# Issuing the attention layers' output stores from the scalar engine's DMA queue instead of the sync engine's

A Trainium2 kernel in raw Bass, reviewed for correctness before it was run.

## The reference

~~~python
import numpy as np
import jax
import jax.numpy as jnp
def _softmax(x, axis=-1):
    return jax.nn.softmax(x, axis=axis)
def _gelu(x):
    return jax.nn.gelu(x, approximate=True)
def _silu(x):
    return jax.nn.silu(x)
def _sigmoid(x):
    return jax.nn.sigmoid(x)
def _layernorm(x, axis=-1, eps=1e-05):
    m = jnp.mean(x, axis=axis, keepdims=True)
    v = jnp.var(x, axis=axis, keepdims=True)
    return (x - m) / jnp.sqrt(v + eps)
def _scatter_add(tgt, idx, src, axis=0):
    return tgt.at[idx].add(src)
def _segment_sum(src, seg, n):
    return jax.ops.segment_sum(src, seg, n)
kernel_name = 'mk_adj_resnorm_d4_adj_r2_b6daa0'
def setup_inputs(seed: int=0):
    np.random.seed(seed)
    _w = jnp.asarray
    def _rec_inputs():
        import jax
        import jax.numpy as jnp
        _gk = jax.random.key(seed)
        x = -0.0005963 + 1.001 * jax.random.normal(jax.random.fold_in(_gk, 1), (32, 256, 384), jnp.float32)
        _a = jax.random.bernoulli(jax.random.fold_in(_gk, 2), 0.015625, (32, 256, 256))
        _a = jnp.logical_or(_a, jnp.swapaxes(_a, -1, -2))
        _a = jnp.logical_or(_a, jnp.eye(256, dtype=bool))
        adj = _a
        return (x, adj)
    x, adj = _rec_inputs()
    def _L0_gnn_setup():
        import jax, jax.numpy as jnp
        import numpy as np
        ATT_HEAD = 12
        IN_DIM = 384
        OUT_DIM = IN_DIM // ATT_HEAD
        LEAKY_ALPHA = 0.2
        B, N = (8, 256)
        key = jax.random.key(seed)
        ks = jax.random.split(key, 8)
        feat_in = jax.random.normal(ks[0], (B, N, IN_DIM), dtype=jnp.float32)
        adj = jax.random.randint(ks[1], (B, N, N), 0, 2) > 0
        lim_W = float(np.sqrt(6.0 / (IN_DIM + OUT_DIM)))
        W = jax.random.uniform(ks[2], (ATT_HEAD, IN_DIM, OUT_DIM), minval=-lim_W, maxval=lim_W, dtype=jnp.float32)
        b = jnp.zeros((OUT_DIM,), dtype=jnp.float32)
        lim_w = float(np.sqrt(6.0 / (OUT_DIM + 1)))
        w_src = jax.random.uniform(ks[3], (ATT_HEAD, OUT_DIM, 1), minval=-lim_w, maxval=lim_w, dtype=jnp.float32)
        w_dst = jax.random.uniform(ks[4], (ATT_HEAD, OUT_DIM, 1), minval=-lim_w, maxval=lim_w, dtype=jnp.float32)
        std_H = float(np.sqrt(2.0 / (IN_DIM + IN_DIM)))
        H_w = jax.random.normal(ks[5], (IN_DIM, IN_DIM), dtype=jnp.float32) * std_H
        H_b = jax.random.normal(ks[6], (IN_DIM,), dtype=jnp.float32) * 0.01
        return {'feat_in': feat_in, 'adj': adj, 'W': W, 'b': b, 'w_src': w_src, 'w_dst': w_dst, 'H_w': H_w, 'H_b': H_b}
    _L0_gnn_all = _L0_gnn_setup()
    _L0_gnn_in = {k: v for k, v in _L0_gnn_all.items() if k in ('W', 'b', 'w_src', 'w_dst', 'H_w', 'H_b')}
    del _L0_gnn_all
    def _L1_gnn_setup():
        import jax, jax.numpy as jnp
        import numpy as np
        B, S, H = (4, 1024, 384)
        NUM_HEADS = 6
        HEAD_SIZE = H // NUM_HEADS
        NEG = -9000000000000000.0
        def _heads(x):
            b, s, _ = x.shape
            return x.reshape(b, s, NUM_HEADS, HEAD_SIZE).transpose(0, 2, 1, 3)
        key = jax.random.key(seed)
        ks = jax.random.split(key, 10)
        seq_inputs = jax.random.normal(ks[0], (B, S, H), dtype=jnp.float32)
        gm = jax.random.randint(ks[1], (B, S, S), 0, 2) > 0
        graph_mask = gm | jnp.eye(S, dtype=bool)[None]
        sc = 1.0 / np.sqrt(H)
        Wq = jax.random.normal(ks[2], (H, H), dtype=jnp.float32) * sc
        bq = jnp.zeros((H,), dtype=jnp.float32)
        Wk = jax.random.normal(ks[3], (H, H), dtype=jnp.float32) * sc
        bk = jnp.zeros((H,), dtype=jnp.float32)
        Wv = jax.random.normal(ks[4], (H, H), dtype=jnp.float32) * sc
        bv = jnp.zeros((H,), dtype=jnp.float32)
        Wf = jax.random.normal(ks[5], (H, H), dtype=jnp.float32) * sc
        bf = jnp.zeros((H,), dtype=jnp.float32)
        return {'seq_inputs': seq_inputs, 'Wq': Wq, 'bq': bq, 'Wk': Wk, 'bk': bk, 'Wv': Wv, 'bv': bv, 'Wf': Wf, 'bf': bf, 'graph_mask': graph_mask}
    _L1_gnn_all = _L1_gnn_setup()
    _L1_gnn_in = {k: v for k, v in _L1_gnn_all.items() if k in ('Wq', 'bq', 'Wk', 'bk', 'Wv', 'bv', 'Wf', 'bf')}
    del _L1_gnn_all
    def _L2_gnn_setup():
        import jax, jax.numpy as jnp
        import numpy as np
        B, S, H = (4, 1024, 384)
        NUM_HEADS = 6
        HEAD_SIZE = H // NUM_HEADS
        NEG = -9000000000000000.0
        def _heads(x):
            b, s, _ = x.shape
            return x.reshape(b, s, NUM_HEADS, HEAD_SIZE).transpose(0, 2, 1, 3)
        key = jax.random.key(seed)
        ks = jax.random.split(key, 10)
        seq_inputs = jax.random.normal(ks[0], (B, S, H), dtype=jnp.float32)
        gm = jax.random.randint(ks[1], (B, S, S), 0, 2) > 0
        graph_mask = gm | jnp.eye(S, dtype=bool)[None]
        sc = 1.0 / np.sqrt(H)
        Wq = jax.random.normal(ks[2], (H, H), dtype=jnp.float32) * sc
        bq = jnp.zeros((H,), dtype=jnp.float32)
        Wk = jax.random.normal(ks[3], (H, H), dtype=jnp.float32) * sc
        bk = jnp.zeros((H,), dtype=jnp.float32)
        Wv = jax.random.normal(ks[4], (H, H), dtype=jnp.float32) * sc
        bv = jnp.zeros((H,), dtype=jnp.float32)
        Wf = jax.random.normal(ks[5], (H, H), dtype=jnp.float32) * sc
        bf = jnp.zeros((H,), dtype=jnp.float32)
        return {'seq_inputs': seq_inputs, 'Wq': Wq, 'bq': bq, 'Wk': Wk, 'bk': bk, 'Wv': Wv, 'bv': bv, 'Wf': Wf, 'bf': bf, 'graph_mask': graph_mask}
    _L2_gnn_all = _L2_gnn_setup()
    _L2_gnn_in = {k: v for k, v in _L2_gnn_all.items() if k in ('Wq', 'bq', 'Wk', 'bk', 'Wv', 'bv', 'Wf', 'bf')}
    del _L2_gnn_all
    def _L3_gnn_setup():
        import jax, jax.numpy as jnp
        import numpy as np
        B, S, H = (4, 1024, 384)
        NUM_HEADS = 6
        HEAD_SIZE = H // NUM_HEADS
        NEG = -9000000000000000.0
        def _heads(x):
            b, s, _ = x.shape
            return x.reshape(b, s, NUM_HEADS, HEAD_SIZE).transpose(0, 2, 1, 3)
        key = jax.random.key(seed)
        ks = jax.random.split(key, 10)
        seq_inputs = jax.random.normal(ks[0], (B, S, H), dtype=jnp.float32)
        gm = jax.random.randint(ks[1], (B, S, S), 0, 2) > 0
        graph_mask = gm | jnp.eye(S, dtype=bool)[None]
        sc = 1.0 / np.sqrt(H)
        Wq = jax.random.normal(ks[2], (H, H), dtype=jnp.float32) * sc
        bq = jnp.zeros((H,), dtype=jnp.float32)
        Wk = jax.random.normal(ks[3], (H, H), dtype=jnp.float32) * sc
        bk = jnp.zeros((H,), dtype=jnp.float32)
        Wv = jax.random.normal(ks[4], (H, H), dtype=jnp.float32) * sc
        bv = jnp.zeros((H,), dtype=jnp.float32)
        Wf = jax.random.normal(ks[5], (H, H), dtype=jnp.float32) * sc
        bf = jnp.zeros((H,), dtype=jnp.float32)
        return {'seq_inputs': seq_inputs, 'Wq': Wq, 'bq': bq, 'Wk': Wk, 'bk': bk, 'Wv': Wv, 'bv': bv, 'Wf': Wf, 'bf': bf, 'graph_mask': graph_mask}
    _L3_gnn_all = _L3_gnn_setup()
    _L3_gnn_in = {k: v for k, v in _L3_gnn_all.items() if k in ('Wq', 'bq', 'Wk', 'bk', 'Wv', 'bv', 'Wf', 'bf')}
    del _L3_gnn_all
    return {'x': x, 'adj': adj, 'L0_gnn_W': _L0_gnn_in['W'], 'L0_gnn_b': _L0_gnn_in['b'], 'L0_gnn_w_src': _L0_gnn_in['w_src'], 'L0_gnn_w_dst': _L0_gnn_in['w_dst'], 'L0_gnn_H_w': _L0_gnn_in['H_w'], 'L0_gnn_H_b': _L0_gnn_in['H_b'], 'L1_gnn_Wq': _L1_gnn_in['Wq'], 'L1_gnn_bq': _L1_gnn_in['bq'], 'L1_gnn_Wk': _L1_gnn_in['Wk'], 'L1_gnn_bk': _L1_gnn_in['bk'], 'L1_gnn_Wv': _L1_gnn_in['Wv'], 'L1_gnn_bv': _L1_gnn_in['bv'], 'L1_gnn_Wf': _L1_gnn_in['Wf'], 'L1_gnn_bf': _L1_gnn_in['bf'], 'L2_gnn_Wq': _L2_gnn_in['Wq'], 'L2_gnn_bq': _L2_gnn_in['bq'], 'L2_gnn_Wk': _L2_gnn_in['Wk'], 'L2_gnn_bk': _L2_gnn_in['bk'], 'L2_gnn_Wv': _L2_gnn_in['Wv'], 'L2_gnn_bv': _L2_gnn_in['bv'], 'L2_gnn_Wf': _L2_gnn_in['Wf'], 'L2_gnn_bf': _L2_gnn_in['bf'], 'L3_gnn_Wq': _L3_gnn_in['Wq'], 'L3_gnn_bq': _L3_gnn_in['bq'], 'L3_gnn_Wk': _L3_gnn_in['Wk'], 'L3_gnn_bk': _L3_gnn_in['bk'], 'L3_gnn_Wv': _L3_gnn_in['Wv'], 'L3_gnn_bv': _L3_gnn_in['bv'], 'L3_gnn_Wf': _L3_gnn_in['Wf'], 'L3_gnn_bf': _L3_gnn_in['bf']}
def reference(x, adj, L0_gnn_W, L0_gnn_b, L0_gnn_w_src, L0_gnn_w_dst, L0_gnn_H_w, L0_gnn_H_b, L1_gnn_Wq, L1_gnn_bq, L1_gnn_Wk, L1_gnn_bk, L1_gnn_Wv, L1_gnn_bv, L1_gnn_Wf, L1_gnn_bf, L2_gnn_Wq, L2_gnn_bq, L2_gnn_Wk, L2_gnn_bk, L2_gnn_Wv, L2_gnn_bv, L2_gnn_Wf, L2_gnn_bf, L3_gnn_Wq, L3_gnn_bq, L3_gnn_Wk, L3_gnn_bk, L3_gnn_Wv, L3_gnn_bv, L3_gnn_Wf, L3_gnn_bf):
    import jax
    import jax.numpy as jnp
    def _L0_gnn_ref(feat_in, adj, W, b, w_src, w_dst, H_w, H_b):
        import jax, jax.numpy as jnp
        import numpy as np
        ATT_HEAD = 12
        IN_DIM = 384
        OUT_DIM = IN_DIM // ATT_HEAD
        LEAKY_ALPHA = 0.2
        B, N = (8, 256)
        h = jnp.einsum('bnd,ade->bane', feat_in, W)
        th = jnp.tanh(h)
        attn_src = jnp.einsum('bane,aeo->bano', th, w_src)
        attn_dst = jnp.einsum('bane,aeo->bano', th, w_dst)
        attn = attn_src + jnp.swapaxes(attn_dst, 2, 3)
        attn = jnp.where(attn >= 0, attn, LEAKY_ALPHA * attn)
        mask = ~adj[:, None, :, :]
        attn = jnp.where(mask, jnp.float32(-999.0), attn)
        attn = jax.nn.softmax(attn, axis=-1)
        feat_out = jnp.einsum('banm,bame->bane', attn, h) + b
        feat_out = jnp.swapaxes(feat_out, 1, 2).reshape(feat_in.shape[0], feat_in.shape[1], -1)
        feat_out = jax.nn.elu(feat_out)
        gate = jax.nn.sigmoid(feat_in @ H_w.T + H_b)
        return gate * feat_out + (1.0 - gate) * feat_in
    def _L1_gnn_ref(seq_inputs, Wq, bq, Wk, bk, Wv, bv, Wf, bf, graph_mask):
        import jax, jax.numpy as jnp
        import numpy as np
        B, S, H = (4, 1024, 384)
        NUM_HEADS = 6
        HEAD_SIZE = H // NUM_HEADS
        NEG = -9000000000000000.0
        def _heads(x):
            b, s, _ = x.shape
            return x.reshape(b, s, NUM_HEADS, HEAD_SIZE).transpose(0, 2, 1, 3)
        q = _heads(seq_inputs @ Wq + bq)
        k = _heads(seq_inputs @ Wk + bk)
        v = _heads(seq_inputs @ Wv + bv)
        scores = jnp.einsum('bhqd,bhkd->bhqk', q, k) / np.sqrt(HEAD_SIZE)
        bias = jnp.where(graph_mask, 0.0, NEG)[:, None]
        probs = jax.nn.softmax(scores + bias, axis=-1)
        ctx = jnp.einsum('bhqk,bhkd->bhqd', probs, v)
        ctx = ctx.transpose(0, 2, 1, 3).reshape(seq_inputs.shape[0], seq_inputs.shape[1], H)
        return ctx @ Wf + bf
    def _L2_gnn_ref(seq_inputs, Wq, bq, Wk, bk, Wv, bv, Wf, bf, graph_mask):
        import jax, jax.numpy as jnp
        import numpy as np
        B, S, H = (4, 1024, 384)
        NUM_HEADS = 6
        HEAD_SIZE = H // NUM_HEADS
        NEG = -9000000000000000.0
        def _heads(x):
            b, s, _ = x.shape
            return x.reshape(b, s, NUM_HEADS, HEAD_SIZE).transpose(0, 2, 1, 3)
        q = _heads(seq_inputs @ Wq + bq)
        k = _heads(seq_inputs @ Wk + bk)
        v = _heads(seq_inputs @ Wv + bv)
        scores = jnp.einsum('bhqd,bhkd->bhqk', q, k) / np.sqrt(HEAD_SIZE)
        bias = jnp.where(graph_mask, 0.0, NEG)[:, None]
        probs = jax.nn.softmax(scores + bias, axis=-1)
        ctx = jnp.einsum('bhqk,bhkd->bhqd', probs, v)
        ctx = ctx.transpose(0, 2, 1, 3).reshape(seq_inputs.shape[0], seq_inputs.shape[1], H)
        return ctx @ Wf + bf
    def _L3_gnn_ref(seq_inputs, Wq, bq, Wk, bk, Wv, bv, Wf, bf, graph_mask):
        import jax, jax.numpy as jnp
        import numpy as np
        B, S, H = (4, 1024, 384)
        NUM_HEADS = 6
        HEAD_SIZE = H // NUM_HEADS
        NEG = -9000000000000000.0
        def _heads(x):
            b, s, _ = x.shape
            return x.reshape(b, s, NUM_HEADS, HEAD_SIZE).transpose(0, 2, 1, 3)
        q = _heads(seq_inputs @ Wq + bq)
        k = _heads(seq_inputs @ Wk + bk)
        v = _heads(seq_inputs @ Wv + bv)
        scores = jnp.einsum('bhqd,bhkd->bhqk', q, k) / np.sqrt(HEAD_SIZE)
        bias = jnp.where(graph_mask, 0.0, NEG)[:, None]
        probs = jax.nn.softmax(scores + bias, axis=-1)
        ctx = jnp.einsum('bhqk,bhkd->bhqd', probs, v)
        ctx = ctx.transpose(0, 2, 1, 3).reshape(seq_inputs.shape[0], seq_inputs.shape[1], H)
        return ctx @ Wf + bf
    x = _layernorm(x + _L0_gnn_ref(x, adj, L0_gnn_W, L0_gnn_b, L0_gnn_w_src, L0_gnn_w_dst, L0_gnn_H_w, L0_gnn_H_b), axis=-1)
    x = _layernorm(x + _L1_gnn_ref(x, L1_gnn_Wq, L1_gnn_bq, L1_gnn_Wk, L1_gnn_bk, L1_gnn_Wv, L1_gnn_bv, L1_gnn_Wf, L1_gnn_bf, adj), axis=-1)
    x = _layernorm(x + _L2_gnn_ref(x, L2_gnn_Wq, L2_gnn_bq, L2_gnn_Wk, L2_gnn_bk, L2_gnn_Wv, L2_gnn_bv, L2_gnn_Wf, L2_gnn_bf, adj), axis=-1)
    x = _layernorm(x + _L3_gnn_ref(x, L3_gnn_Wq, L3_gnn_bq, L3_gnn_Wk, L3_gnn_bk, L3_gnn_Wv, L3_gnn_bv, L3_gnn_Wf, L3_gnn_bf, adj), axis=-1)
    return x
_drawn_inputs = setup_inputs
def setup_inputs(seed=0):
    import zlib
    import numpy as np
    out = dict(_drawn_inputs(seed))
    spreads = {'L0_gnn_b': (0.0, 0.1),
     'L1_gnn_bq': (0.0, 0.1),
     'L1_gnn_bk': (0.0, 2.0),
     'L1_gnn_bv': (0.0, 0.1),
     'L1_gnn_bf': (0.0, 0.1),
     'L2_gnn_bq': (0.0, 0.321),
     'L2_gnn_bk': (0.0, 2.0),
     'L2_gnn_bv': (0.0, 0.1),
     'L2_gnn_bf': (0.0, 0.1),
     'L3_gnn_bq': (0.0, 0.33),
     'L3_gnn_bk': (0.0, 2.0),
     'L3_gnn_bv': (0.0, 0.1),
     'L3_gnn_bf': (0.0, 0.1)}
    factors = {'L0_gnn_H_b': 24.541}
    for name, (base, spread) in spreads.items():
        noise = np.random.default_rng([zlib.crc32(name.encode()), seed]).standard_normal(out[name].shape)
        drawn = base * np.exp(spread * noise) if base else spread * noise
        out[name] = jnp.asarray(drawn.astype(out[name].dtype))
    for name, factor in factors.items():
        out[name] = (out[name] * factor).astype(out[name].dtype)
    return out
~~~

## The kernel before

This version passed the check below.

Parts that the change does not touch are left out, as marked.

~~~python
import concourse.bass as bass
from concourse import mybir
from contextlib import ExitStack
F32 = mybir.dt.float32
F32R = mybir.dt.float32r
BF16 = mybir.dt.bfloat16
U8 = mybir.dt.uint8
ALU = mybir.AluOpType
ACT = mybir.ActivationFunctionType
P = 128
B, N, D = 32, 256, 384
NT = N // P
DC = D // P
HALVES = B // 2
EPS = 1e-5
GAT_HEADS, GAT_DIM = 12, 32
HEADS, HEAD_DIM = 6, 64
LAYERS = 3
NEG = -9000000000000000.0
MASKED_GAT = -1e30
BIG = 3e38
START = 8
# ... lines 23 to 27 left out
def f32(ap):
    return ap.bitcast(F32)
def g_every_slot(eng, slot):
    slot((0, 0), (0, 1), None)
    for pair in range(HALVES - 1):
        slot((pair, 1), (pair + 1, 0), (pair, 0))
        slot((pair + 1, 0), (pair + 1, 1), (pair, 1))
def every_slot_of_all_layers(slot, behind=3):
    def sample(i):
        return divmod(i, 2) if 0 <= i < LAYERS * B else None
    for i in range(2, LAYERS * B + behind):
        slot(*(sample(i - k) for k in range(behind + 1)))
def layer_of(half):
    return half // HALVES
def held(eng, sem, value, passed):
    eng.wait_ge(sem, value)
    eng.sem_inc(passed, 1)
def product(pe, out, a, b, first=True, last=True):
    pe.matmul(out, a[1], b[0], start=first, stop=False)
    pe.matmul(out, a[0], b[1], start=False, stop=False)
    return pe.matmul(out, a[0], b[0], start=False, stop=last)
def network(nc, x, adj, gat_w, gat_sd, gat_b, gat_hb, att_w, att_b_col, att_b_row, ident_dram, sel_dram, y, turned_dram):
    g_STEPS = 9
    BLOCK = 32
    BLOCKS = P // BLOCK
    RUN = 2 * NT * NT * BLOCK
# ... lines 54 to 57 left out
    Q, K, V, O = range(4)
    with ExitStack() as ctx:
        def sb(name, shape, dt=F32, within=ctx):
            return within.enter_context(nc.sbuf_tensor(name, shape, dt))
        def sem(name):
            return ctx.enter_context(nc.semaphore(name))
# ... lines 64 to 74 left out
        rstd = sb("rstd", [P, NT])
        out_sb = [sb(f"out{p}", [P, NT, D]) for p in range(2)]
        bc, br = sb("bc", [P, LAYERS, 3, DC]), sb("br", [P, LAYERS, D])
        nmax = sb("nmax", [P, 2, HEADS, NT])
# ... lines 79 to 140 left out
        s_ps = [ctx.enter_context(nc.psum_tensor(f"s{i}", [P, NT, N], F32)) for i in range(2)]
        pt_ps = [ctx.enter_context(nc.psum_tensor(f"pt{i}", [P, NT, N], F32)) for i in range(2)]
        cx_ps = ctx.enter_context(nc.psum_tensor("cx", [P, 512], F32))
        pj_ps = [ctx.enter_context(nc.psum_tensor(f"pj{i}", [P, 512], F32)) for i in range(3)]
        cx_banks = [cx_ps[:, 0:N], pt_ps[0][:, 0, :], pt_ps[1][:, 0, :]]
        passed = sem("passed")
        g_x_loaded = [sem(f"g_x_loaded{p}") for p in range(2)]
        g_stored = [sem(f"g_stored{p}") for p in range(2)]
# ... lines 149 to 168 left out
        x_loaded = [sem(f"x_loaded{p}") for p in range(2)]
        stored = [sem(f"stored{p}") for p in range(2)]
        bias_loaded, w_loaded = sem("bias_loaded"), sem("w_loaded")
        w_part_loaded = [sem(f"w_part_loaded{p}") for p in range(2)]
# ... lines 173 to 185 left out
        ct_hi_done, ct_split = sem("ct_hi_done"), sem("ct_split")
        bn, aggr, var_eps, rstd_done, ln_done = sem("bn"), sem("aggr"), sem("var_eps"), sem("rstd_done"), sem("ln_done")
        g_X, g_H, g_TT, g_SD, g_G, g_LAST = 0, 2, 4, 6, 7, 8
        g_Z_GROUP = 2
# ... lines 190 to 205 left out
        def g_back_bank(half, t):
            return pj_ps[2 if half == HALVES - 1 else g_BACK_BANK[t]]
        X, QK = (0, 1), (2, 3, 4)
        HI_STEPS = len(X) + len(QK)
        CROSSING_BANKS = (dict(x0=0, x1=1, qk0=1, v0=0, qk1=1, v1=0, qk2=1), dict(x0=0, x1=1, qk0=0, qk1=1, qk2=0, v0=1))
        BANK_ORDER = ("x0", "v1", "x1", "back0", "back1", "qk0", "qk1", "qk2", "v0")
# ... lines 212 to 223 left out
        def fetches(half, u):
            return 16 * (half * 2 + u + 1) + START
        def tokens(pt):
            return pt.rearrange("p b (t q) -> p t b q", t=NT)
        PARTS = 4 * DC
        Q_LO, Q_HI, K_HI, K_LO = range(4)
        def pieces(layer, part):
            return 16 * ((layer - 1) * PARTS // 2 + part // 2 + 1) + START
        def weights_split(layer):
            return PARTS * (layer + 1)
        STACK_Q, STACK_K, STACK_K_LO = range(3)
        def split_slot(u, c):
            return split[(u + c) % 2]
        def moves_of(half, u, samples_back=0):
            return half * 64 + (u - samples_back) * 32 + 32 + START
        def scored(half, u, c):
            return at(HEADS, half, u, 2 * c + 2 - HEADS)
        def rows_of(s):
            return slice(s * HEAD_DIM, (s + 1) * HEAD_DIM)
        def samples(half, u):
            return y[bass.ds(half * 2 + u, 1), :, :].rearrange("o (t p) d -> p (o t) d", p=P)
        first, second = (0, 0), (0, 1)
        g_even, g_odd = (HALVES - 1, 0), (HALVES - 1, 1)
        end = LAYERS * HALVES - 1
        block = ctx.enter_context(nc.Block())
        @block.sync
        def _(sp):
            def g_load(half, u):
                s = half * 2 + u
                sp.dma_start(x_sb[u][:, :, :], x[bass.ds(s, 1), :, :].rearrange("o (t p) d -> p (o t) d", p=P)).then_inc(g_x_loaded[u], 16)
                sp.dma_start(adj_sb[u][:, :, :], adj[bass.ds(s, 1), :, :].rearrange("o (t p) d -> p (o t) d", p=P)).then_inc(g_x_loaded[u], 16)
            def g_store(half, u):
                held(sp, g_ln_done, at(NT, half, u, NT), passed)
                sp.dma_start(y[bass.ds(half * 2 + u, 1), :, :].rearrange("o (t p) d -> p (o t) d", p=P), out_sb[u][:, :, :]).then_inc(g_stored[u], 16)
            def load(pair, u):
                sp.dma_start(x_sb[u][:, :, :], samples(pair, u)).then_inc(x_loaded[u], 16)
                sp.dma_start(adj_sb[u][:, :, :], adj[bass.ds(pair * 2 + u, 1), :, :].rearrange("o (t p) d -> p (o t) d", p=P)).then_inc(x_loaded[u], 16)
            def store(half, u):
                held(sp, ln_done, at(NT, half, u, NT), passed)
                sp.dma_start(samples(half % HALVES, u), out_sb[u][:, :, :]).then_inc(stored[u], 16)
            def load_again(half, u):
                if half == LAYERS * HALVES - 1:
                    return
                pair = (half + 1) % HALVES
                held(sp, x_biased, at(1, half, u, 1), passed)
                if half < HALVES - 1:
                    sp.wait_ge(g_stored[u], 16 * (pair + 1) + START)
                load(pair, u)
            def load_part(new):
                layer, part = layer_of(new[0]) + 1, 2 * (new[0] % HALVES) + new[1] - 4
                if layer == LAYERS or not 0 <= part < PARTS:
                    return
                m, c = divmod(part, DC)
                if layer >= 2:
                    sp.wait_ge(back_made, at(NT, (layer - 1) * HALVES - 1, 1, NT))
                held(sp, w_part_loaded[part % 2], pieces(layer, part) - 16, passed)
                sp.dma_start(w_whole[layer % 2][:, m, c, :], att_w[layer, :, (m * DC + c) * D:(m * DC + c + 1) * D]).then_inc(w_part_loaded[part % 2], 16)
            def move(half, u, c):
                held(sp, pj_read, split_of(half, u, QK[c]), passed)
                held(sp, scores, scored(half, u, c), passed)
                for s in range(2):
                    sp.dma_start(f32(stack[rows_of(1 - s), c, s, STACK_Q:STACK_K + 1, :]), f32(split_slot(u, c)[rows_of(s), Q_LO:K_HI + 1:2, :])).then_inc(moved[c], 16)
            def lay(half, u, c):
                b = turn_buffer(u, c)
                held(sp, turned, turns(half, u, c), passed)
                sp.wait_ge(fetched[c], fetches(half, u) - 16)
                sp.dma_start(turned_dram[c].rearrange("b (r k) n -> (b r) (k n)", k=BLOCKS),
                             turned_sb[b][:, :, :].rearrange("p k n -> p (k n)")).then_inc(laid[b], 16)
            def fetch(half, u, c):
                sp.wait_ge(laid[turn_buffer(u, c)], landings(half, u, c))
                held(sp, contexts, at(DC, half, u, c + 1 - DC), passed)
                sp.dma_start(pt_sb[:, c, :, :], turned_dram[c].rearrange("b p n -> p b n")).then_inc(fetched[c], 16)
            def slot(new, cur, prev, old, stored):
                if prev:
                    lay(*prev, 1)
                if stored:
                    store(*stored)
                elif prev == first:
                    g_store(*g_odd)
                if cur:
                    move(*cur, 2)
                if prev:
                    fetch(*prev, 1)
                    lay(*prev, 2)
                if cur:
                    load_again(*cur)
                if prev:
                    fetch(*prev, 2)
                if new:
                    move(*new, 0)
                if cur:
                    lay(*cur, 0)
                if new:
                    move(*new, 1)
                    load_part(new)
                if cur:
                    fetch(*cur, 0)
            def crossing():
                for c in range(DC):
                    move(*first, c)
                load_again(*first)
                g_store(*g_even)
                move(*second, 0)
                lay(*first, 0)
                move(*second, 1)
                fetch(*first, 0)
            start(sp, *g_stored, *stored, *moved, *laid, *fetched, *w_part_loaded)
            g_load(0, 0)
            sp.dma_start(ident[:, :], ident_dram).then_inc(g_ident_loaded, 16)
            for m in range(2):
                sp.dma_start(g_w_stage[:, m], gat_w[:, m]).then_inc(g_w_loaded[m], 16)
            for tile, source in ((g_sel, sel_dram), (g_sd_stage, gat_sd), (g_hb_stage, gat_hb)):
                sp.dma_start(tile[:], source).then_inc(g_consts_loaded, 16)
            sp.dma_start(g_b_sb[:, :], gat_b.partition_broadcast(P)).then_inc(g_consts_loaded, 16)
            g_load(0, 1)
            for layer in range(LAYERS):
                sp.dma_start(bc[:, layer, :, :], att_b_col[layer:layer + 1, :, :].rearrange("o p n -> p (o n)").rearrange("p (m c) -> p m c", m=3)).then_inc(bias_loaded, 16)
                sp.dma_start(br[:, layer, :], att_b_row[layer:layer + 1, :].rearrange("o n -> (o n)").partition_broadcast(P)).then_inc(bias_loaded, 16)
            sp.dma_start(w_whole[0][:, :, :, :], att_w[bass.ds(0, 1), :, :].rearrange("o p n -> p (o n)").rearrange("p (m c n) -> p m c n", m=4, c=DC)).then_inc(w_loaded, 16)
            def g_load_again(half, u):
                held(sp, g_x_used, at(1, half, u, 1), passed)
                g_load(half + 1, u)
            g_load_again(0, 0)
            g_load_again(0, 1)
            g_store(0, 0)
            for i in range(HALVES - 2):
                g_load_again(i + 1, 0)
                g_store(i, 1)
                g_load_again(i + 1, 1)
                g_store(i + 1, 0)
            held(sp, g_x_used, at(1, *g_even, 1), passed)
            sp.wait_ge(g_stored[0], 16 + START)
            load(*first)
            g_store(HALVES - 2, 1)
            held(sp, g_x_used, at(1, *g_odd, 1), passed)
            sp.wait_ge(g_stored[1], 16 + START)
            load(*second)
            crossing()
            every_slot_of_all_layers(slot, behind=4)
            for u in range(2):
                sp.wait_ge(g_stored[u], 16 * HALVES + START)
                sp.wait_ge(stored[u], 16 * HALVES * LAYERS + START)
        @block.gpsimd
        def _(pool):
            start(pool, normed, mask_ready, x_biased, rstd_done, var_eps, ln_done, g_z_right_done, g_mask_ready, g_x_share, g_x_used, g_ctx_bias, g_summed, g_rstd_done, g_var_eps, g_ln_done)
            pool.memset(half_neg[:, :], -0.5).then_inc(half_ready, 1)
            def g_make_mask(half, u, prev):
                if prev:
                    pool.wait_ge(g_scores, at(GAT_HEADS, *prev, GAT_HEADS))
                held(pool, g_x_loaded[u], half * 32 + 32, passed)
                pool.tensor_scalar(g_mask[u][:, :, :], adj_sb[u][:, :, :], -1.0, -MASKED_GAT, ALU.add, ALU.mult).then_inc(g_mask_ready, 1)
            def g_spread_targets(half, u, prev):
                if prev:
                    pool.wait_ge(g_scores, at(GAT_HEADS, *prev, GAT_HEADS))
                held(pool, g_pj_read, g_reads(half, u, g_SD), passed)
                for h in range(0, GAT_HEADS, g_Z_GROUP):
                    heads = slice(h, h + g_Z_GROUP)
                    shape = [P, g_Z_GROUP, N]
                    pool.tensor_tensor(g_z_right[u][:, heads, :], f32(g_s_dst[u][:, :]).unsqueeze(1).to_broadcast(shape),
                                       g_sel[:, heads].unsqueeze(2).to_broadcast(shape), ALU.mult).then_inc(g_z_right_done, 1)
            def g_inverse_std(half, u, eps):
                held(pool, g_aggr, at(NT, half, u, NT), passed)
                pool.tensor_scalar(var[:, :], mv[:, :, 1], eps, None, ALU.add).then_inc(g_var_eps, 1)
                pool.wait_ge(g_var_eps, at(1, half, u, 1))
                pool.tensor_tensor(rstd[:, :], var[:, :], half_neg[:, :], ALU.pow).then_inc(g_rstd_done, 1)
            def g_add_bias(half, u):
                for t in range(NT):
                    pool.wait_ge(g_back_read, at(NT, half, u, t + 1))
                    last = pool.tensor_tensor(g_cx[:, t, :], g_cx[:, t, :], g_b_sb[:, :], ALU.add)
                last.then_inc(g_ctx_bias, 1)
            def g_total(half, u):
                held(pool, g_gated, at(1, half, u, 1), passed)
                pool.tensor_tensor(mix[:, :, :], mix[:, :, :], residual[u][:, :, :], ALU.add).then_inc(g_summed, 1)
            def g_share_of_x(half, u):
                pool.wait_ge(g_summed, at(1, half, u, -1))
                held(pool, g_gate_done, at(NT, half, u, NT), passed)
                pool.tensor_scalar(residual[u][:, :, :], g_gate[u][:, :, :], -1.0, 3.0, ALU.mult, ALU.add).then_inc(g_x_share, 1)
                pool.wait_ge(g_x_share, at(1, half, u, 1))
                pool.tensor_tensor(residual[u][:, :, :], residual[u][:, :, :], x_sb[u][:, :, :], ALU.mult).then_inc(g_x_used, 1)
            def g_layer_norm(half, u):
                pool.wait_ge(g_stored[u], half * 16 + START)
                held(pool, g_rstd_done, at(1, half, u, 1), passed)
                for t in range(NT):
                    pool.tensor_scalar(out_sb[u][:, t, :], mix[:, t, :], mv[:, t, 0:1], rstd[:, t:t + 1], ALU.subtract, ALU.mult).then_inc(g_ln_done, 1)
            def g_slot(cur, nxt, prev):
                if cur:
# ... lines 410 to 421 left out
            def make_mask(half, u, prev):
                if prev:
                    pool.wait_ge(maxed, at(HEADS, *prev, HEADS))
                held(pool, x_loaded[u], half * 32 + 32, passed)
                pool.tensor_scalar(mask[u][:, :, :], adj_sb[u][:, :, :], -1.0, -NEG * HEAD_DIM ** 0.5, ALU.add, ALU.mult).then_inc(mask_ready, 1)
            def add_output_bias(half, u, layer):
# ... lines 428 to 432 left out
            def inverse_std(half, u, eps):
                held(pool, aggr, at(NT, half, u, NT), passed)
                pool.tensor_scalar(var[:, :], mv[:, :, 1], eps, None, ALU.add).then_inc(var_eps, 1)
                pool.wait_ge(var_eps, at(1, half, u, 1))
                pool.tensor_tensor(rstd[:, :], var[:, :], half_neg[:, :], ALU.pow).then_inc(rstd_done, 1)
            def layer_norm(half, u):
                if half == 0:
                    pool.wait_ge(g_stored[u], 16 * HALVES + START)
                pool.wait_ge(stored[u], half * 16 + START)
                held(pool, rstd_done, at(1, half, u, 1), passed)
                for t in range(NT):
                    pool.tensor_scalar(out_sb[u][:, t, :], mix[:, t, :], mv[:, t, 0:1], rstd[:, t:t + 1], ALU.subtract, ALU.mult).then_inc(ln_done, 1)
            def normalise(half, u, c):
                b = turn_buffer(u, c)
                heads = slice(2 * b, 2 * b + 2)
                held(pool, inverted, turns(half, u, c), passed)
                pool.tensor_tensor(probs[:, heads, :, :].rearrange("p h t n -> p (h t) n"), probs[:, heads, :, :].rearrange("p h t n -> p (h t) n"),
                                   recs[:, u, 2 * c:2 * c + 2, :].rearrange("p h t -> p (h t)").unsqueeze(2).to_broadcast([P, 2 * NT, N]),
                                   ALU.mult).then_inc(normed, 1)
            def split_weights(layer, part):
# ... lines 453 to 458 left out
                pool.tensor_copy(hi, whole).then_inc(w_hi_done, 1)
                held(pool, w_hi_done, weights_split(layer - 1) + part + 1, passed)
                pool.tensor_tensor(lo, whole, f32(hi), ALU.subtract).then_inc(w_split, 1)
            def slot(new, cur, prev, old):
                if prev:
                    normalise(*prev, 2)
                if cur:
                    add_output_bias(*cur, layer_of(cur[0]))
                    normalise(*cur, 0)
                if old:
                    inverse_std(*old, EPS)
                if cur:
                    normalise(*cur, 1)
                if new:
                    part = 2 * (new[0] % HALVES) + new[1] - 5
                    if 0 <= part < PARTS and layer_of(new[0]) + 1 < LAYERS:
                        split_weights(layer_of(new[0]) + 1, part)
                    make_mask(*new, prev)
                if old:
                    layer_norm(*old)
            def crossing():
                g_share_of_x(*g_odd)
# ... lines 481 to 504 left out
            pool.wait_ge(g_hb_ready, 1)
            for pair in range(HALVES - 1):
                g_slot((pair, 1), (pair + 1, 0), (pair, 0))
                if 2 * pair < PARTS:
# ... lines 509 to 512 left out
            crossing()
            every_slot_of_all_layers(slot)
        @block.scalar
        def _(act):
# ... lines 517 to 616 left out
                if cur:
                    g_exp(*cur, 9)
                    g_exp(*cur, 10)
                    g_exp(*cur, 11)
                    g_even_pt(*cur, 4)
                    g_copy_ct(*cur, 1)
            def copy_v(half, u, t):
                act.wait_ge(v_made, at(NT, half, u, t + 1))
                act.wait_ge(contexts, at(DC, half, u, -DC))
                act.activation(v_sb[u][:, t, :], bank(half, u, f"v{t}")[:, 0:D], ACT.Identity).then_inc(v_read, 1)
            def high_xt(half, u, t):
                act.wait_ge(pj_made, split_of(half, u, X[t]))
                act.activation(xt_hi[:, :, t * P:(t + 1) * P], bank(half, u, f"x{t}")[:, 0:D].rearrange("p (c n) -> p c n", c=DC), ACT.Identity).then_inc(pj_hi, 1)
            def high_qk(half, u, c, layer):
                act.wait_ge(pj_made, split_of(half, u, QK[c]))
                act.wait_ge(moved[(c + 1) % DC], moves_of(half, u, 0 if c == DC - 1 else 1))
                act.wait_ge(owned, at(DC, half, u, c - 1))
                for m, part in ((Q, Q_HI), (K, K_HI)):
                    last = act.activation(split_slot(u, c)[:, part, :], bank(half, u, f"qk{c}")[:, m * N:(m + 1) * N], ACT.Identity, bias=bc[:, layer, m, c:c + 1])
                last.then_inc(pj_hi, 1)
            def own_rows(half, u, c):
                act.wait_ge(pj_read, split_of(half, u, QK[c]))
                act.wait_ge(scores, scored(half, u, c))
                for s in range(2):
                    last = act.activation(stack[rows_of(s), c, s, :, :], f32(split_slot(u, c)[rows_of(s), Q_HI:K_LO + 1, :]), ACT.Identity)
                last.then_inc(owned, 1)
            def exp(half, u, h):
                act.wait_ge(maxed, at(HEADS, half, u, h + 1))
                act.wait_ge(turned, turns(half, u, h // 2 - 2))
                for t in range(NT):
                    last = act.activation(probs[:, (HEADS * u + h) % 4, t, :], logits[:, h % 2, t, :], ACT.Exp, scale=-1.0,
                                          bias=nmax[:, u, h, t:t + 1], accum_out=sums[:, u, h, t:t + 1])
                last.then_inc(exped, 1)
            def high_ct(half, u, c, layer):
                act.wait_ge(contexts, at(DC, half, u, c + 1))
                act.wait_ge(back_made, at(NT, half, u, -NT))
                act.activation(ct_hi[u][:, c, :], cx_banks[c], ACT.Identity, bias=bc[:, layer, V, c:c + 1]).then_inc(ct_hi_done, 1)
            def slot(new, cur, prev, old):
                if old:
                    high_ct(*old, 2, layer_of(old[0]))
                if new:
                    high_xt(*new, 0)
                if cur:
                    own_rows(*cur, 1)
                if new:
                    high_xt(*new, 1)
                if cur:
                    copy_v(*cur, 1)
                    exp(*cur, 0)
                    exp(*cur, 1)
                    own_rows(*cur, 2)
                if new:
                    high_qk(*new, 0, layer_of(new[0]))
                if cur:
                    exp(*cur, 2)
                    exp(*cur, 3)
                if new:
                    high_qk(*new, 1, layer_of(new[0]))
                    own_rows(*new, 0)
                if cur:
                    exp(*cur, 4)
                    exp(*cur, 5)
                if prev:
                    high_ct(*prev, 0, layer_of(prev[0]))
                if new:
                    high_qk(*new, 2, layer_of(new[0]))
                if prev:
                    high_ct(*prev, 1, layer_of(prev[0]))
                if new:
                    copy_v(*new, 0)
            def crossing():
                g_relu(*g_odd, 0)
                g_relu(*g_odd, 1)
                g_even_pt(*g_even, 5)
                g_gate_tanh(*g_odd, 1)
                g_exp(*g_odd, 0)
                g_relu(*g_odd, 2)
                g_relu(*g_odd, 3)
                high_xt(*first, 0)
                g_exp(*g_odd, 1)
                high_xt(*first, 1)
                g_exp(*g_odd, 2)
                g_copy_ct(*g_even, 2)
                g_relu(*g_odd, 4)
                g_exp(*g_odd, 3)
                g_relu(*g_odd, 5)
                g_exp(*g_odd, 4)
                g_relu(*g_odd, 6)
                g_exp(*g_odd, 5)
# ... lines 706 to 715 left out
                g_exp(*g_odd, 8)
                g_relu(*g_odd, 10)
                high_qk(*first, 1, 0)
                g_copy_ct(*g_odd, 0)
                act.wait_ge(zeroed, 1)
                own_rows(*first, 0)
                g_relu(*g_odd, 11)
                g_exp(*g_odd, 9)
                g_elu_exp(*g_even)
                g_even_pt(*g_odd, 3)
                g_exp(*g_odd, 10)
                high_qk(*first, 2, 0)
                copy_v(*first, 1)
                g_exp(*g_odd, 11)
                g_even_pt(*g_odd, 4)
                g_copy_ct(*g_odd, 1)
                high_xt(*second, 0)
                g_even_pt(*g_odd, 5)
                high_xt(*second, 1)
                own_rows(*first, 1)
                exp(*first, 0)
                exp(*first, 1)
                g_copy_ct(*g_odd, 2)
                high_qk(*second, 0, 0)
                own_rows(*first, 2)
                exp(*first, 2)
                high_qk(*second, 1, 0)
                exp(*first, 3)
                own_rows(*second, 0)
                g_elu_exp(*g_odd)
                exp(*first, 4)
                high_qk(*second, 2, 0)
                exp(*first, 5)
                copy_v(*second, 0)
            g_slot(None, (0, 0), None)
            g_every_slot(act, g_slot)
            crossing()
            every_slot_of_all_layers(slot)
        @block.vector
        def _(dve):
            start(dve, pj_read, back_read, maxed, inverted, turned, ct_split, bn, aggr, g_pj_read, g_hi_copied, g_back_read, g_maxed, g_inverted, g_pt_odd_read, g_ctx_min, g_elu_done, g_gated, g_bn, g_aggr)
            def g_lo_of_step(half, u, k):
                ps = g_pj_bank(k)
                if k in g_COPY_STEPS:
                    hi, lo, first = (xt_hi, xt_lo, g_X) if k < g_H else (g_tt_hi, g_tt_lo, g_TT)
                    cols = slice((k - first) * P, (k - first + 1) * P)
                    src = ps[:, 0:D].rearrange("p (c n) -> p c n", c=DC)
                    dve.wait_ge(g_pj_made, g_step(half, u, k) + 1)
                    dve.tensor_copy(hi[:, :, cols], src).then_inc(g_hi_copied, 1)
                    dve.wait_ge(g_hi_copied, at(len(g_COPY_STEPS), half, u, g_COPY_STEPS[k]))
                    dve.tensor_tensor(lo[:, :, cols], src, f32(hi[:, :, cols]), ALU.subtract).then_inc(g_pj_read, 1)
                    return
                dve.wait_ge(g_pj_hi, at(len(g_HI_STEPS), half, u, g_HI_STEPS[g_SD]))
                for part, q in ((g_z_left, 3), (g_s_dst, 1)):
                    rows = slice(32 * q, 32 * q + 32)
                    last = dve.tensor_tensor(part[u][rows, :], ps[rows, 0:N], f32(part[u][rows, :]), ALU.subtract)
                last.then_inc(g_pj_read, 1)
            def g_invert(half, u):
                dve.wait_ge(g_exped, at(GAT_HEADS, half, u, GAT_HEADS))
                dve.reciprocal(g_recs[:, u, :, :], g_sums[:, u, :, :]).then_inc(g_inverted, 1)
            def g_divide(half, u, t):
                dve.wait_ge(g_inverted, at(1, half, u, 1))
                dve.wait_ge(g_back_made, at(NT, half, u, t + 1))
                dve.tensor_tensor(g_cx[:, t, :].rearrange("p (h e) -> p h e", e=GAT_DIM),
                                  g_back_bank(half, t)[:, 0:D].rearrange("p (h e) -> p h e", e=GAT_DIM),
                                  g_recs[:, u, :, t].unsqueeze(2).to_broadcast([P, GAT_HEADS, GAT_DIM]), ALU.mult).then_inc(g_back_read, 1)
            def g_elu_argument(half, u):
                dve.wait_ge(g_ctx_bias, at(1, half, u, 1))
                dve.tensor_scalar(g_ce[:, :, :], g_cx[:, :, :], 0.0, None, ALU.min).then_inc(g_ctx_min, 1)
            def g_elu_and_gate(half, u):
                dve.wait_ge(g_ctx_exp, at(1, half, u, 1))
                dve.scalar_tensor_tensor(g_cx[:, :, :], g_ce[:, :, :], -1.0, g_cx[:, :, :], ALU.add, ALU.max).then_inc(g_elu_done, 1)
                dve.wait_ge(g_elu_done, at(1, half, u, 1))
                dve.wait_ge(g_ln_done, at(NT, half, u, 0))
                dve.scalar_tensor_tensor(mix[:, :, :], g_gate[u][:, :, :], 1.0, g_cx[:, :, :], ALU.add, ALU.mult).then_inc(g_gated, 1)
            def g_statistics(half, u):
# ... lines 792 to 794 left out
                for t in range(NT):
                    held(dve, g_bn, at(NT, half, u, t + 1), passed)
                    dve.bn_aggr(mv[:, t, :], stats[:, t, :]).then_inc(g_aggr, 1)
            def g_maximum(half, u, h):
                held(dve, g_lrelu, at(GAT_HEADS, half, u, h + 1), passed)
                for t in range(NT):
                    last = dve.tensor_tensor_reduce(
# ... lines 802 to 873 left out
            def mask_and_max(half, u, h):
                if h == 0:
                    dve.wait_ge(mask_ready, at(1, half, u, 1))
                dve.wait_ge(scores, at(HEADS, half, u, h + 1))
                held(dve, exped, at(HEADS, half, u, h - 1), passed)
                for t in range(NT):
                    last = dve.tensor_tensor_reduce(
# ... lines 881 to 899 left out
            def add_back(half, u, t):
                if (half, u, t) == (0, 0, 0):
                    dve.wait_ge(g_ln_done, at(NT, *g_odd, NT))
                dve.wait_ge(x_biased, at(1, half, u, 1))
                dve.wait_ge(ln_done, at(NT, half, u, 0))
                dve.wait_ge(back_made, at(NT, half, u, t + 1))
                dve.tensor_tensor(mix[:, t, :], bank(half, u, f"back{t}")[:, 0:D], residual[u][:, t, :], ALU.add).then_inc(back_read, 1)
            def statistics(half, u, t):
                dve.wait_ge(back_read, at(NT, half, u, t + 1))
                dve.bn_stats(stats[:, t, :], mix[:, t, :]).then_inc(bn, 1)
                held(dve, bn, at(NT, half, u, t + 1), passed)
                dve.bn_aggr(mv[:, t, :], stats[:, t, :]).then_inc(aggr, 1)
            def slot(new, cur, prev, old):
                if old:
                    low_ct(*old, 1, layer_of(old[0]))
                if prev:
                    invert(*prev, 2)
                if old:
                    low_ct(*old, 2, layer_of(old[0]))
                if new:
                    low_xt(*new, 0)
# ... lines 921 to 925 left out
                if prev:
                    turn(*prev, 2)
                if old:
                    add_back(*old, 0)
                if cur:
                    invert(*cur, 0)
                if old:
                    statistics(*old, 0)
                    add_back(*old, 1)
                if cur:
                    mask_and_max(*cur, 2)
                if old:
                    statistics(*old, 1)
                if cur:
                    mask_and_max(*cur, 3)
# ... lines 941 to 1028 left out
            crossing()
            every_slot_of_all_layers(slot)
        @block.tensor
        def _(pe):
# ... lines 1033 to 1180 left out
            def transpose_x(half, u, t):
                if (half, u) == second:
                    pe.wait_ge(v_read, at(NT, *first, NT))
                    pe.wait_ge(pj_read, split_of(*first, QK[2]))
                elif half and t == 0:
                    pe.wait_ge(pj_read, split_of(half, u, QK[2 if (half, u) == (1, 0) else 1]) - HI_STEPS)
                elif half:
                    pe.wait_ge(v_read, at(NT, half, u, 1 - NT))
                    pe.wait_ge(g_back_read, at(NT, *g_odd, NT))
# ... lines 1190 to 1194 left out
            def make_qk(half, u, chunk, layer):
                if chunk == 0:
                    pe.wait_ge(w_split, weights_split(layer))
                    pe.wait_ge(pj_read, split_of(half, u, X[1]))
                elif (half, u) == first:
                    pe.wait_ge(pj_read, split_of(half, u, QK[chunk - 1]))
                elif (half, u) == second:
                    pe.wait_ge(pj_read, split_of(half, u, (X[1], QK[0])[chunk - 1]))
                else:
# ... lines 1204 to 1213 left out
            def make_v(half, u, t, layer):
                if (half, u) == first:
                    pe.wait_ge(v_read, at(NT, half, u, t))
                elif (half, u) == second:
                    pe.wait_ge(pj_read, split_of(half, u, QK[1 + t]))
                    pe.wait_ge(v_read, at(NT, half, u, t))
# ... lines 1220 to 1227 left out
            def make_back(half, u, t, new, cur, layer):
                if t == 0:
                    pe.wait_ge(ct_split, at(DC, half, u, DC))
                    pe.wait_ge(pj_read, split_of(*new, X[0]) if new else split_of(end, 1, QK[2]))
                elif cur:
                    pe.wait_ge(v_read, at(NT, *cur, NT))
                pe.wait_ge(back_read, at(NT, half, u, t + 1 - NT))
# ... lines 1235 to 1252 left out
            def pair_of_contexts(half, u, c):
# ... lines 1254 to 1262 left out
                last.then_inc(contexts, 1)
            def slot(new, cur, prev, old):
                if cur:
                    scores_of(*cur, 0)
# ... lines 1267 to 1271 left out
                if new:
                    transpose_x(*new, 1)
                if old:
                    make_back(*old, 0, new, cur, layer_of(old[0]))
                if cur:
                    scores_of(*cur, 2)
                if old:
                    make_back(*old, 1, new, cur, layer_of(old[0]))
                if new:
                    make_qk(*new, 0, layer_of(new[0]))
# ... lines 1282 to 1354 left out
            crossing()
            every_slot_of_all_layers(slot)
def kernel(**inputs):
    import numpy as np
# ... lines 1359 to 1374 left out
    arrays = {
# ... lines 1376 to 1379 left out
        "gat_b": np.tile(a["L0_gnn_b"], GAT_HEADS),
        "gat_hb": np.concatenate([np.tile(np.concatenate([a["L0_gnn_H_b"][None], np.zeros((31, D), np.float32)]), (2, 1)), np.zeros((P - 64, D), np.float32)]),
# ... lines 1382 to 1389 left out
    drams = [nc.dram_tensor(n, v.shape, mybir.dt.from_np(v.dtype), kind="ExternalInput").ap() for n, v in arrays.items()]
    y = nc.dram_tensor("y", (B, N, D), F32, kind="ExternalOutput").ap()
    turned = nc.dram_tensor("turned", (DC, P // 32, P, 8 * 32), F32).ap()
# ... lines 1393 to 1395 left out
~~~

## The change

The sync engine carries the loads, the Q/K moves and the trips of the turned probabilities through DRAM, and a store in that same stream can hold the others up while it waits for a layer norm. The change takes the three attention layers' stores of `out_sb` off the sync engine and issues them from the scalar engine, in the middle of its slot after `own_rows(*cur, 2)`. The scalar slot takes a fifth sample, `done`, four places behind the newest, and the sync slot goes back to four. The semaphores `ln_done` and `stored` keep their counts, and the GAT stores stay on the sync engine.

~~~diff
--- before.py
+++ after.py
@@ -257,11 +257,8 @@
                 sp.dma_start(y[bass.ds(half * 2 + u, 1), :, :].rearrange("o (t p) d -> p (o t) d", p=P), out_sb[u][:, :, :]).then_inc(g_stored[u], 16)
             def load(pair, u):
                 sp.dma_start(x_sb[u][:, :, :], samples(pair, u)).then_inc(x_loaded[u], 16)
                 sp.dma_start(adj_sb[u][:, :, :], adj[bass.ds(pair * 2 + u, 1), :, :].rearrange("o (t p) d -> p (o t) d", p=P)).then_inc(x_loaded[u], 16)
-            def store(half, u):
-                held(sp, ln_done, at(NT, half, u, NT), passed)
-                sp.dma_start(samples(half % HALVES, u), out_sb[u][:, :, :]).then_inc(stored[u], 16)
             def load_again(half, u):
                 if half == LAYERS * HALVES - 1:
                     return
                 pair = (half + 1) % HALVES
@@ -292,14 +289,12 @@
             def fetch(half, u, c):
                 sp.wait_ge(laid[turn_buffer(u, c)], landings(half, u, c))
                 held(sp, contexts, at(DC, half, u, c + 1 - DC), passed)
                 sp.dma_start(pt_sb[:, c, :, :], turned_dram[c].rearrange("b p n -> p b n")).then_inc(fetched[c], 16)
-            def slot(new, cur, prev, old, stored):
+            def slot(new, cur, prev, old):
                 if prev:
                     lay(*prev, 1)
-                if stored:
-                    store(*stored)
-                elif prev == first:
+                if prev == first:
                     g_store(*g_odd)
                 if cur:
                     move(*cur, 2)
                 if prev:
@@ -358,9 +353,9 @@
             held(sp, g_x_used, at(1, *g_odd, 1), passed)
             sp.wait_ge(g_stored[1], 16 + START)
             load(*second)
             crossing()
-            every_slot_of_all_layers(slot, behind=4)
+            every_slot_of_all_layers(slot)
             for u in range(2):
                 sp.wait_ge(g_stored[u], 16 * HALVES + START)
                 sp.wait_ge(stored[u], 16 * HALVES * LAYERS + START)
         @block.gpsimd
@@ -650,9 +645,12 @@
             def high_ct(half, u, c, layer):
                 act.wait_ge(contexts, at(DC, half, u, c + 1))
                 act.wait_ge(back_made, at(NT, half, u, -NT))
                 act.activation(ct_hi[u][:, c, :], cx_banks[c], ACT.Identity, bias=bc[:, layer, V, c:c + 1]).then_inc(ct_hi_done, 1)
-            def slot(new, cur, prev, old):
+            def store(half, u):
+                held(act, ln_done, at(NT, half, u, NT), passed)
+                act.dma_start(samples(half % HALVES, u), out_sb[u][:, :, :]).then_inc(stored[u], 16)
+            def slot(new, cur, prev, old, done):
                 if old:
                     high_ct(*old, 2, layer_of(old[0]))
                 if new:
                     high_xt(*new, 0)
@@ -664,8 +662,10 @@
                     copy_v(*cur, 1)
                     exp(*cur, 0)
                     exp(*cur, 1)
                     own_rows(*cur, 2)
+                if done:
+                    store(*done)
                 if new:
                     high_qk(*new, 0, layer_of(new[0]))
                 if cur:
                     exp(*cur, 2)
@@ -749,9 +749,9 @@
                 copy_v(*second, 0)
             g_slot(None, (0, 0), None)
             g_every_slot(act, g_slot)
             crossing()
-            every_slot_of_all_layers(slot)
+            every_slot_of_all_layers(slot, behind=4)
         @block.vector
         def _(dve):
             start(dve, pj_read, back_read, maxed, inverted, turned, ct_split, bn, aggr, g_pj_read, g_hi_copied, g_back_read, g_maxed, g_inverted, g_pt_odd_read, g_ctx_min, g_elu_done, g_gated, g_bn, g_aggr)
             def g_lo_of_step(half, u, k):
~~~

## The check

The check is the build for the chip, then a run in the instruction-level simulator with its race detector on. The run must end, and the outputs must be finite and agree with the reference within bounds. The ways it can end:

A. it passes
B. a data race: two accesses to the same memory (SBUF, PSUM or DRAM) that nothing orders, a PSUM bank conflict among them
C. a semaphore race: a wait that different increments can meet, or an increment or clear that is not ordered with a wait and can change what the wait sees
D. deadlock or hang: instructions wait on each other for ever, whether the build finds the cycle, the simulator stops, or the run times out
E. NaN or inf turns up in an output or on the way
F. wrong values: finite, but they differ from the reference by more than the check allows
G. a read of memory that was never written or still holds another tile's data, or an access out of bounds
H. the build refuses the kernel: no space, an operand or instruction that the hardware rules do not allow, or a check of the builder such as low-precision accumulation
I. the chip stops the program with an error

## The review, before the run

**Slot arithmetic.** `range(2, LAYERS * B + behind)` gives the scalar engine slots 2 to 99. `done` is sample i-4, so samples 0 to 95 are each stored once. At slot 99 the other four arguments are `None` and every use is guarded. The sync engine now ends at slot 98; its last work is `fetch(*prev, 2)` at slot 97. `prev == first` holds only at slot 2, where the old `stored` was `None`, so `g_store(*g_odd)` is still issued once, in the same place.

**Deadlock, the first suspicion.** The scalar engine stops in slot i at `held(act, ln_done, at(NT, half, u, NT), passed)` for sample i-4.
- Pool runs that `layer_norm` at the end of its slot i-1, just after `make_mask` for sample i-1.
- Earlier in slot i the scalar engine has already run `exp(*cur, 0)` for sample i-1. That needs `maxed`, which needs `mask_ready` from this same `make_mask`.
- The new wait therefore adds only `rstd_done`, which pool made earlier in that slot, and `stored[u] >= half * 16 + START`. The latter is the store of sample i-6, issued in scalar slot i-2. There is no cycle.
- In the tail, slot 97 stores sample 93. Its norm in pool slot 96 needs exps and `copy_v` from scalar slot 96 only.
- Slot 98 runs `high_ct` for sample 95 before it stores 94, and slot 99 stores 95.
- At the start, `layer_norm` of half 0 waits for `g_stored[u] >= 264`. Those stores are issued in the sync crossing and in slot 2.

**`out_sb`.** Pool writes it and the store reads after `ln_done`. Pool's next write to the same parity waits for `stored[u]`, so one store per semaphore is in flight.

**`y` in DRAM.** Store and reload are now on different queues, so queue position cannot be what orders them.
- The load of half h+1 in layer 1 or 2 reads what `store(h-15, u)` wrote.
- Pool waited for that store in `layer_norm(h-14, u)`, long before `add_output_bias(h, u)` raised `x_biased`.
- `load_again` holds on `x_biased`, so the semaphore chain is complete. The DMA page of the Trainium skill says that only the completion count, not a shared queue, orders dependent DMAs, and the chain meets that.
- A store overwriting `y` follows the load that read it, through `x_loaded` to `ln_done`.

**`stored` semaphore.** `start(sp, ... *stored ...)` still adds the initial 8, while the 16s now come from the scalar queue. The sync engine does the start before its first load. Every store depends on loads, so the two kinds of increment are ordered. The final wait is 16·48+8 = 776, met by 48 stores per parity.

**What the sync engine loses.** It no longer waits on `ln_done`, so each later sync DMA needs its own order.
- `x_sb`: `move(*cur, 2)` waits for `pj_read` of QK[2], after PE's transposes, and `load_again` waits for `x_biased`.
- `adj_sb`: `make_mask` precedes `x_biased` in pool's stream.
- `stack`: `move` holds on `scores`.
- `pt_sb`: `fetch` holds on `contexts`.
- `turned_dram`: `lay` waits for `fetched[c]`, and `fetch` waits for `laid`.
- `w_whole[1]`: first written in slot 4, after slot 2's `g_store(*g_odd)` held on the last `g_ln_done`. Any reuse of GAT space is covered.
- `w_whole[0]`: guarded by `back_made`.
- Slots 2 and 3 already ran without an attention store.

**Legality and numerics.** A plain copy from the scalar queue is ordinary hardware DMA. The access pattern, shape and dtype are unchanged, and no arithmetic moves. `passed` gains a further incrementing engine, but sync, pool and vector already share it and no shown line waits on it.

**Least trust.** `stored` is seeded by one engine and incremented by another's DMAs, and some bodies are left out. Any hidden order that ran through the sync engine's old `ln_done` wait would show there.

Chances: A 90%, B 3%, C 3%, D 2%, E 0.3%, F 0.5%, G 0.5%, H 0.5%, I 0.2%.

Forecast: A

## The result

The version passed the check. It also gave the right result on a Trainium2 chip.

## Which parts matter

Each of these was run through the same check:

- the change without its part at lines 261 to 263 (from `def store(half, u):`) of the kernel before: passed the check

## Why

The check passed and the chip gave the right result. The one part that was run apart, keeping `def store(half, u):` in the sync block, also passed. After the change nothing in the sync slot calls that function, so this run shows only that its removal has no effect. The rest of the explanation rests on the code.

**The new wait in the scalar stream.** In slot i the scalar engine stops at `held(act, ln_done, at(NT, half, u, NT), passed)` for sample i-4. Pool makes that norm with `layer_norm(*old)` at the end of its slot i-1, directly after `make_mask(*new, prev)` for sample i-1. The scalar engine's `exp(*cur, 0)`, earlier in the same slot, already waits for `maxed` of sample i-1. That in turn waits for `mask_ready` from that same `make_mask`. So up to slot 96 pool is already at the norm when the store is reached; slots 97 to 99 have no `cur` and rest on the review's lines on the tail. Apart from `rstd_done`, which pool itself raises earlier in that slot, and `g_stored[u]` for half 0, what can still hold pool there is `pool.wait_ge(stored[u], half * 16 + START)`, met by the store of sample i-6, which stands in scalar slot i-2.

A small slip would have closed a cycle: storing `old` (sample i-3) at this place, not run. In pool's slot i, `normalise(*cur, 1)` stands before `layer_norm(*old)` and waits for `inverted`. That needs the exps of heads 2 and 3, judging by names, since the body of `invert` is left out. In the scalar slot, `exp(*cur, 2)` and `exp(*cur, 3)` stand after the store. The scalar engine would wait for pool's norm while pool waited for exps behind the scalar engine's own wait.

**Trips and counts.** With `behind=4` the range is 2 to 99, and `done` runs over samples 0 to 95, 48 per parity. Each store adds 16, so `stored[u]` ends at 8 + 48·16 = 776, which is the sync engine's last wait, `16 * HALVES * LAYERS + START`. Giving the scalar slot a `done` sample without any trip beyond 98 would have left sample 95 unstored and that last wait unmet (not run).

**`y` in DRAM.** A layer's store and the next layer's load of the same rows now sit on two queues. From h = 15 on, the load in `load_again(h, u)` reads what `store(h-15, u)` wrote. Pool waited for that store's completion before `layer_norm(h-14, u)`, in its slot 2(h-14)+u+3. Pool's `add_output_bias(h, u)` comes in slot 2h+u+1, and `load_again` holds on `x_biased`. Semaphores order the pair, not queue position. Standing behind the store in the sync stream would not by itself have given a load any order with the store's data.

**`out_sb`.** The store reads after `ln_done`. Pool's next write to the same parity waits for `stored[u]`. Only one store per semaphore is in flight, so its count cannot be filled by another's partial completion.

**The sync engine without its `ln_done` wait.** `move`, `fetch`, `lay`, `load_again` and `load_part` each keep their own wait. `g_store(*g_odd)` is still reached once, at slot 2, where `stored` was `None` before.

**Not settled.** The memory plan and the body of `add_output_bias` are left out, so that no other buffer leaned on the old sync wait rests on the race detector's pass. No timing is shown, so whether the sync engine gained anything is unknown.

## On a chip

A simulator pass leaves open how DMAs on two queues complete against each other on hardware; the Trainium skill's DMA page says that completion is not FIFO even for one issuing engine, and that only the full completion count shows the data has landed. The code waits for full counts of `stored`, and the run on a Trainium2 chip gave the right result.

## The review in hindsight

The forecast was right. The deciding step was to place the new `ln_done` wait against pool's slot: the store of sample i-4 needs a norm that stands right after a `make_mask` which `exp(*cur, 0)` already depends on, so "There is no cycle." The second was the chain from `stored` through `layer_norm(h-14, u)` to `x_biased`, which showed that the reload of `y` never relied on the shared queue.

One list is short. For slot 97 it says the norm of sample 93 "needs exps and `copy_v` from scalar slot 96 only". It also needs `high_ct(*old, 2, ...)`, the first line of that same scalar slot. Since that line too lies before slot 97, the conclusion stands.

## What to carry to other kernels

When a DMA moves to another engine's queue, look for every later DMA that stood behind it and find the semaphore chain that orders the two; by the Trainium skill's DMA page a shared queue is no substitute for it. Then write out, slot by slot, what the new issuing engine must still do for the engine it now waits on, and put the wait after that work. Recount the trips at the tail, so that every transfer is issued and the last wait's total is reached.
